# A change to a kernel

A Trainium2 kernel in raw Bass. Each change is traced through the code before it is run; then its result is given, and at the end why.

## The inputs

From the reference program:

~~~python
kernel_name = 'mk_conv_preact_d2_conv_nhwc768_r2_94e408'
~~~

The reference program's inputs, by name, type and shape:

~~~text
x: float32 [4, 32, 32, 384]
L0_conv_in_proj_w: float32 [384, 384]
L0_conv_conv_w: float32 [192, 1, 3, 3]
L0_conv_conv_b: float32 [192]
L0_conv_x_proj_w: float32 [4, 56, 192]
L0_conv_dt_projs_w: float32 [4, 192, 24]
L0_conv_dt_projs_b: float32 [4, 192]
L0_conv_A_logs: float32 [768, 16]
L0_conv_Ds: float32 [768]
L0_conv_out_norm_g: float32 [192]
L0_conv_out_norm_b: float32 [192]
L0_conv_out_proj_w: float32 [384, 192]
L1_conv_w_qkv: float32 [384, 1152]
L1_conv_b_qkv: float32 [1152]
L1_conv_w_proj: float32 [384, 384]
L1_conv_b_proj: float32 [384]
L1_conv_rel_pos_h: float32 [95, 32]
L1_conv_rel_pos_w: float32 [95, 32]
~~~

## The kernel

This version passes the check below. Parts that the changes do not touch are left out, as marked.

~~~python
import math
from contextlib import ExitStack
import concourse.bass as bass
from concourse import mybir
P = 128
B, IMG, C = 4, 32, 384
L = IMG * IMG
CT = C // P
HALF = L // 2
DI, NST, RANK, DIRS = 192, 16, 24, 4
SEQ = DIRS * DI // P
XT = 64
# ... lines 13 to 65 left out
ACT_MID = {("yf", 0): 24, ("sq", 0): 25, ("yf", 1): 28.5, ("sq", 1): 29, ("rstd",): 32.5, ("affine", 0): 35.2,
           ("affine", 1): 35.5, ("rstd2",): 64.5, ("norm", 0): 78, ("norm", 1): 79, ("norm", 2): 79.5}
POOL_FRONT = {("cap", 0): 17, ("u", 0): 21.5, ("cap", 1): 27.5, ("u", 1): 32, ("cap", 3): 54, ("gate", 1): 61,
              ("cap", 2): 65.5, ("gate", 0): 70.5, ("rest",): 84}
# ... lines 70 to 78 stand in the diff
    jobs = [(b + 1, job) for job in due(front if b else first, i)] if b + 1 < B else []
    return jobs + ([(b + 2, job) for job in due(front, i - ITEMS)] if b + 2 < B else [])
def in_order(table):
    return sorted(table, key=table.get)
# ... lines 83 to 87 left out
AX_X = mybir.AxisListType.X
# ... lines 89 to 93 left out
ATT_MATS = {"w_qkv": (3 * P, 3 * C), "cos": (P, L), "sin": (P, L), "head_rows": (NH, C),
            "rel_h": (P, REL * HG), "rel_w": (P, REL * HG), "w_proj": (3 * P, C)}
COLS = {
    "conv_b": 2, "dt_b": SEQ, "a_log": SEQ * NST, "skip": 2 * DIRS,
# ... lines 98 to 107 stand in the diff
    ctx = ExitStack()
    with ctx:
# ... lines 110 to 116 stand in the diff
        for name, (rows, width) in KEPT.items():
            W[name] = sb(name, [min(rows, P), max(rows // P, 1), width])
        COL = {name: sb(name, [P, width]) for name, width in COLS.items()}
        SEL = sb("sel", [3 * 2 * NST, NST, P], BF16)
# ... lines 121 to 134 left out
        PS = ctx.enter_context(nc.psum_tensor("PS", [P, 8 * HALF], F32))
        def banks(k, n=2):
            return PS[:, k * HALF:(k + n) * HALF]
        JOB, C_PSUM, DA, Y_PSUM = banks(0), banks(2), banks(4), banks(6)
# ... lines 139 to 159 left out
        ACC = slots(28, 2)
        W["taps"] = arena[:, 30 * L:32 * L].rearrange("p (k c) -> p k c", k=1)
        XH, EZ = slot(32), slot(38)
        E0, BROWS = XH, XH
        ZS = slots(33, 2)
        XP = slot(35)[:, 0:(IMG // 2 + 2) * IMG]
# ... lines 166 to 187 left out
        RELC = from_mats(30, 2)
# ... lines 189 to 192 left out
        OUT = from_mats(30, 3)
        row_sum = slot(35)[:, L - QB * NH:L].rearrange("p (t h) -> p t h", t=QB)
        RT = from_mats(10)[:, 0, :]
        columns = signal("columns_loaded", unit=16)
        first_mats = signal("first_mats", unit=16)
# ... lines 198 to 211 stand in the diff
        pad_psum, xp_saved = signal("pad_psum"), signal("xp_saved")
        pads_zero = signal("pads_zero")
        z_psum, z_saved, z_gated = signal("z_psum"), signal("z_saved"), signal("z_gated")
        z_stored = signal("z_stored", unit=16)
        taps_loaded = signal("taps_loaded", unit=16)
# ... lines 217 to 221 left out
        bc_hi, bc_rest, bc_mid, bc_last, bc_lo = [signal(f"bc_{k}") for k in ("hi", "rest", "mid", "last", "lo")]
        bcs_loaded, b_stored = signal("bcs_loaded", unit=16), signal("b_stored", unit=16)
        b_loaded = [signal(f"b_loaded_{r}", unit=16) for r in range(R3)]
# ... lines 225 to 231 left out
        xr_loaded, z_loaded = signal("xr_loaded", unit=16), signal("z_loaded", unit=16)
        y_psum, yf_saved = signal("y_psum"), signal("yf_saved")
        sq_ready, var_psum = signal("sq_ready"), signal("var_psum")
        rstd_ready, ys_ready, ya_ready, yg_ready = [
            signal(k) for k in ("rstd_ready", "ys_ready", "ya_ready", "yg_ready")]
        op_psum, x_added = signal("op_psum"), signal("x_added")
# ... lines 238 to 244 stand in the diff
        raw_saved = signal("raw_saved", 4 * GROUPS)
        cos_done = signal("cos_done", 4 * GROUPS)
        sin_done = signal("sin_done", 4 * GROUPS)
        rope_ready = signal("rope_ready", 4 * GROUPS)
# ... lines 249 to 266 left out
        pj_read = signal("pj_read", 2 * CT)
        dve_step = signal("dve_step")
        def steps(eng, sig):
            count = [0]
            def link(ins):
                count[0] += 1
# ... lines 273 to 282 stand in the diff
            return step_banks(s if s < 3 else 2 * s - 2)
        def turned_place(s):
            return step_banks(2 * s + 3)
# ... lines 286 to 309 left out
        block = ctx.enter_context(nc.Block())
        @block.sync
        def _(sp):
            def load_mats(which, sig):
                for name in which:
                    rows = which[name][0]
                    at = W[name][:, :, :] if name in KEPT else W[name]
                    sp.dma_start(at, mats[name].rearrange("(k p) c -> p k c", k=max(rows // P, 1))
# ... lines 318 to 330 stand in the diff
                    sp.dma_start(z_rows[f, 0:P, :], ZS[:, 0, :]).then_inc(z_stored.sem, 16)
                    sp.dma_start(z_rows[f, P:DI, :], ZS[0:XT, 1, :]).then_inc(z_stored.sem, 16)
                elif what == "b_store":
                    sp.wait_ge(b_saved.sem, b_saved.at(f + 1))
                    for g in range(2):
                        sp.dma_start(b_rows[f, 32 * g:32 * g + 32, :], BROWS[64 * g:64 * g + 32, :]
                                     ).then_inc(b_stored.sem, 16)
                else:
                    for part, ready in enumerate((bc_hi, bc_mid, bc_lo)):
                        sp.wait_ge(ready.sem, ready.at(f + 1))
# ... lines 341 to 351 stand in the diff
                    for j, rows in ((0, slice(0, P)), (1, slice(P, DI))):
# ... lines 353 to 365 stand in the diff
                if at >= R3:
                    sp.wait_ge(dbu_ready.sem, dbu_ready.at(at - R3 + 1))
                if i == 0:
                    sp.wait_ge(b_stored.sem, b_stored.at(2 * (b + 1)))
                for rows, order in b_parts(t):
                    row = 32 * (t // 3) + NST * order + n
# ... lines 372 to 378 stand in the diff
            load_mats({"w_in": SCAN_MATS["w_in"]}, first_mats)
            load_mats({"last_taps": KEPT["last_taps"], "taps": SPREAD_MATS["taps"]}, taps_loaded)
            load_mats({name: SCAN_MATS[name] for name in SCAN_MATS if name != "w_in"}, first_mats)
# ... lines 382 to 401 stand in the diff
            for j in range(HG):
# ... lines 403 to 417 stand in the diff
                    return [(QX[0:HD, j, :], q), (QX[2 * HD:3 * HD, j, :], q),
                            (KX[0:HD, j, :], k[:, 0:HALF]), (KX[2 * HD:3 * HD, j, :], k[:, HALF:L]),
                            (QX[HD:2 * HD, j, :], rel), (QX[3 * HD:4 * HD, j, :], rel)]
                for k, (ready, count) in enumerate(((rope_ready, 2), (rope_ready, 4), (rel_saved, 2))):
                    sp.wait_ge(ready.sem, ready.after(b, count))
                    for j in range(HG):
                        for dst, src in operands(0, j)[2 * k:2 * k + 2]:
                            sp.dma_start(dst, src).then_inc(head_loaded[j].sem, 16)
                for g in range(1, GROUPS):
                    sp.wait_ge(rope_ready.sem, rope_ready.after(b, ROPE_FOR[g]))
                    sp.wait_ge(rel_saved.sem, rel_saved.after(b, REL_FOR[g]))
                    for j in range(HG):
# ... lines 430 to 448 stand in the diff
                for k, (lhs, rhs) in enumerate(pairs):
                    last = pe.matmul(dst, lhs, rhs(h), start=(k == 0), stop=(k == len(pairs) - 1))
                return last
            def product(dst, pairs):
                for h in range(2):
                    for k, (lhs, rhs) in enumerate(pairs):
                        last = pe.matmul(dst[:, half(h)], lhs, rhs(h), start=(k == 0), stop=(k == len(pairs) - 1))
# ... lines 456 to 458 left out
            def add_halves(dst, lhs, rhs, start, stop):
                for h in range(2):
                    last = pe.matmul(dst[:, half(h)], lhs, rhs[:, half(h)], start=start, stop=stop,
# ... lines 462 to 471 left out
            xn = [flat(XN[:, k, :]) for k in range(CT)]
            idn, cm = W["ident"][:, 0, :], W["chan_mean"][:, 0, :]
            centre = [W["centre"][:, 0, 0:DI], W["centre"][:, 0, DI:2 * DI], W["turned_centre"][:, 0, :]]
            def convolve(m, j):
# ... lines 476 to 480 left out
                src = (XH, XP)[m].rearrange("p (h w) -> p h w", w=IMG)
                dst = JOB.rearrange("p (h w) -> p h w", w=IMG)
                x0, x1 = max(0, -dx), IMG - max(0, dx)
                for first in range(0, (IMG, IMG // 2)[m], IMG // 2):
# ... lines 485 to 487 left out
                    last = pe.matmul(dst[:, y0:y1, x0:x1], diag, src[:, y0 + dy + m:y1 + dy + m, x0 + dx:x1 + dx],
                                     start=(j == 0), stop=(j == 8), skip_group_check=True)
                return last
            def front(f, what, *args):
# ... lines 492 to 496 left out
                elif what == "xh":
                    k, = args
                    if k == 0:
                        pe.wait_ge(xn_normed.sem, xn_normed.at(f + 1))
                    last = add_halves(JOB, W["w_in"][:, k, 0:P], XN[:, k, :], k == 0, k == CT - 1)
                    if k == CT - 1:
                        last.then_inc(xh_psum.sem, 1)
                elif what == "pad":
                    k, = args
# ... lines 506 to 509 left out
                    for part, row, first_row, n_rows in ((0, 1, 0, 15), (1, 0, 15, 16), (0, 16, 15, 2), (1, 16, 31, 1)):
                        last = pe.matmul(PADDED[XT * part:XT * part + XT, row * IMG:(row + n_rows) * IMG],
                                         W["w_in"][:, k, P:DI], XN[:, k, first_row * IMG:(first_row + n_rows) * IMG],
# ... lines 513 to 515 left out
                elif what == "conv":
                    m, j = args
# ... lines 518 to 530 left out
                elif what == "z":
                    part, k = args
# ... lines 533 to 539 left out
                    last = add_halves(JOB[0:rows, :], W["w_in"][:, k, c0:c0 + rows], XN[:, k, :], k == 0, k == CT - 1)
                    if k == CT - 1:
                        last.then_inc(z_psum.sem, 1)
                else:
                    k, = args
# ... lines 545 to 555 left out
            def mid(m, what, *args):
                if (what, *args) in (("y", 0, 0), ("out", 0)) and m + 1 < B:
                    pe.wait_ge(dt_free.sem, dt_free.at(SEQ * (m + 1) + (3 if what == "y" else 5)))
                if what == "y":
                    j, k = args
                    if k == 0 and j == 0:
                        pe.wait_ge(y_saved.sem, y_saved.at(3 * m + 3))
                    elif k == 0:
                        pe.wait_ge(sq_ready.sem, sq_ready.at(2 * m + 1))
                    if j == 0:
                        last = add_halves(JOB, centre[k][:, 0:P], YSB[:, k, :], k == 0, k == 2)
                    else:
                        last = add_halves(JOB[0:XT, :], centre[k][:, P:DI], YSB[:, k, :], k == 0, k == 2)
                    if k == 2:
                        last.then_inc(y_psum.sem, 1)
                elif what == "var":
                    k, = args
                    if k == 0:
                        pe.wait_ge(sq_ready.sem, sq_ready.at(2 * m + 2))
                        last = add_halves(JOB, cm, sq(m, 0), True, False)
                    else:
                        last = add_halves(JOB, cm[0:XT, :], sq(m, 1)[0:XT, :], False, True)
                        last.then_inc(var_psum.sem, 1)
                elif what == "out":
                    k, = args
                    h, c = divmod(k, CT)
                    if k == 0:
                        pe.wait_ge(yg_ready.sem, yg_ready.at(2 * m + 2))
                    elif k >= 2:
                        pe.wait_ge(x_added.sem, x_added.at(2 * CT * m + k - 1))
                    half_product(banks(k % 2, 1), h, [
                        (W["w_out"][:, 0, c * P:(c + 1) * P], flat(yf(m, 0))),
                        (W["w_out"][0:XT, 1, c * P:(c + 1) * P], flat(yf(m, 1)[0:XT, :]))]).then_inc(op_psum.sem, 1)
                else:
                    pe.wait_ge(x_added.sem, x_added.at(2 * CT * (m + 1)))
                    pe.wait_ge(gn2_stats.sem, gn2_stats.at(m + 1))
                    group_stats(1).then_inc(gn2_psum.sem, 1)
# ... lines 593 to 640 left out
            for job in in_order(PE_FRONT):
                front(0, *job)
# ... lines 643 to 645 left out
            for b in range(B):
                for i in range(ITEMS):
# ... lines 648 to 657 left out
                    for f, job in front_due(PE_FRONT, PE_FIRST, b, i):
                        front(f, *job)
                    if b:
                        for job in due(PE_MID, i):
                            mid(b - 1, *job)
            accumulate(ITEMS * B - 1)
            for job in in_order(PE_MID):
                mid(B - 1, *job)
# ... lines 666 to 676 stand in the diff
                        last.then_inc(v_psum.sem, 1)
                job_saved = {"proj": raw_saved, "rel": rel_saved, "relh": relh_saved}
                def job(phase, m, blocks=()):
                    kind, n = JOBS[phase][m]
# ... lines 681 to 685 left out
                    dst = banks(job_bank(phase, m), 1)
                    if kind == "proj":
# ... lines 688 to 690 left out
                        half_product(dst, h, [(W["w_qkv"][:, k, c0:c0 + P], xn[k]) for k in range(CT)]
                                     ).then_inc(proj_psum.sem, 1)
                    elif kind == "relh":
                        g, h = divmod(n, 2)
                        pe.wait_ge(rope_ready.sem, rope_ready.after(b, (2, 6, 8)[g]))
                        for r in range(IMG // 2):
                            at = h * IMG // 2 + r
                            t, row = divmod(r, HG)
                            last = pe.matmul(dst[IMG * row:IMG * row + IMG, t * P:(t + 1) * P],
# ... lines 700 to 703 left out
                    else:
# ... lines 705 to 707 left out
                        for r in range(lines):
                            at = part * lines + r
                            last = pe.matmul(dst[:, r * groups * IMG:(r + 1) * groups * IMG],
# ... lines 711 to 759 left out
                def late(job):
                    if job[0] == "sums":
# ... lines 762 to 766 left out
                        elif job[1] == 3:
                            pe.wait_ge(pj_read.sem, pj_read.after(b, CT))
# ... lines 769 to 783 left out
                    else:
                        m, h = job[1:]
                        pe.wait_ge(on_ready.sem, on_ready.after(b, norm_count(2, h)))
                        if m:
                            pe.wait_ge(pj_read.sem, pj_read.after(b, m))
# ... lines 789 to 822 left out
                project(2, (0, 1))
                late(("norm", 2, 1))
                weigh(QB * GROUPS - 1, 0, 1)
# ... lines 826 to 832 stand in the diff
            dve.memset(eps[:, :], LN_EPS)
            dve.memset(log_small[:, :], LOG_SMALL)
            dve.memset(less_small[:, :], -SMALL)
            dve.memset(gate_shift[:, :], -1.2 * GATE_Q)
# ... lines 837 to 845 left out
            link_a = steps(dve, dve_a)
            def stats(r, src, k, h):
                return dve.bn_stats(bn[r][:, k, h, :], src[:, k, half(h)])
# ... lines 849 to 858 left out
                link_a(dve.tensor_scalar(g_neg[r][:, :], mean, -1.0, None, ALU.mult))
                link_a(dve.tensor_tensor(g_tmp[r][:, :], g_neg[r][:, :], mean, ALU.mult))
                dve.tensor_tensor(g_tmp[r][:, :], g_tmp[r][:, :], square, ALU.add).then_inc(done.sem, 1)
# ... lines 862 to 869 stand in the diff
                        link_a(last)
                elif what == "moments":
                    group_moments(0, gn1_stats)
                elif what == "var":
                    dve.wait_ge(gn1_psum.sem, gn1_psum.at(f + 1))
                    group_variance(0, gn1_var)
                else:
                    dve.wait_ge(z_gated.sem, z_gated.at(2 * f + 2))
                    dve.wait_ge(bc_hi.sem, bc_hi.at(f + 1))
                    dve.tensor_tensor(REST, JOB, BCP[:, 0, :], ALU.subtract).then_inc(bc_rest.sem, 1)
            def mid(m, what, *args):
                if what == "scale":
                    j, = args
                    rows = slice(0, (P, XT)[j])
                    if j == 0:
                        dve.wait_ge(rstd_ready.sem, rstd_ready.at(m + 1))
                    dve.tensor_tensor(yf(m, j)[rows, :], yf(m, j)[rows, :], JOB[rows, :], ALU.mult
                                      ).then_inc(ys_ready.sem, 1)
# ... lines 888 to 894 stand in the diff
                        dve.tensor_tensor(X[:, c, half(h)], X[:, c, half(h)], banks(k % 2, 1), ALU.add
                                          ).then_inc(x_added.sem, 1)
                    if k:
                        h, c = divmod(k - 1, CT)
                        dve.wait_ge(x_added.sem, x_added.at(2 * CT * m + k))
                        last = stats(1, X, c, h)
                        if k == 2 * CT:
                            link_a(last)
                elif what == "moments":
                    group_moments(1, gn2_stats)
                else:
                    dve.wait_ge(gn2_psum.sem, gn2_psum.at(m + 1))
                    group_variance(1, gn2_var)
# ... lines 908 to 922 left out
            for job in in_order(DVE_FRONT):
                front(0, *job)
# ... lines 925 to 928 left out
            for b in range(B):
                for i in range(ITEMS):
# ... lines 931 to 933 left out
                    for f, job in front_due(DVE_FRONT, DVE_FIRST, b, i):
                        front(f, *job)
                    if b:
                        for job in due(DVE_MID, i):
                            mid(b - 1, *job)
            times_c(ITEMS * B - 1)
# ... lines 940 to 947 stand in the diff
                    if kind == "proj":
                        h, raw = n % 2, RAW[n if n < 4 else n % 2]
                        dve.wait_ge(raw_saved.sem, raw_saved.after(b, n + 1))
                        if n >= 2:
                            dve.wait_ge(rope_ready.sem, rope_ready.after(b, n - 1))
                        dve.tensor_tensor(RT2[0:XT, h, :], raw[XT:P, :], W["sin"][XT:P, 0, half(h)], ALU.mult)
# ... lines 954 to 961 stand in the diff
                                dve.wait_ge(loaded.sem, loaded.after(b, HEAD_DMAS))
                        part, groups, lines = (n, 1, IMG // 2) if n < 2 else (n - 2, 2, IMG // 4)
                        at = slice(part * lines, (part + 1) * lines)
                        dst = RELC[:, 0:groups, :].rearrange("p g (h w) -> p g h w", h=IMG)[:, :, :, at]
                        src = src.rearrange("p (w g h) -> p g h w", g=groups, h=IMG)
                        for g in range(groups):
                            last = dve.tensor_copy(dst[:, g], src[:, g])
                        last.then_inc(rel_saved.sem, 1)
                    elif kind == "relh":
                        g, h = divmod(n, 2)
                        dve.wait_ge(relh_psum.sem, relh_psum.after(b, n + 1))
                        dve.tensor_copy(RELH[g][:, half(h)].rearrange("p (t j k) -> p t j k", j=HG, k=IMG),
                                        src.rearrange("p (t k j) -> p t j k", j=HG, k=IMG)
# ... lines 975 to 982 left out
                def late(job):
# ... lines 984 to 991 left out
                    elif job[0] == "norm":
# ... lines 993 to 995 left out
                        link(dve.tensor_tensor(OT[:, g, half(h)], OT[:, g, half(h)], banks(7, 1), ALU.mult))
                        dve.tensor_scalar(OT[:, g, half(h)], OT[:, g, half(h)], COL["b_qkv"][:, 6 + g:7 + g], None,
                                          ALU.add).then_inc(on_ready.sem, 1)
                    else:
                        m, h = job[1:]
                        if m == 0 and h == 0:
                            dve.wait_ge(x_loaded.sem, x_loaded.after(b, 1))
                        dve.wait_ge(pj_psum.sem, pj_psum.after(b, CT * h + m + 1))
                        dve.scalar_tensor_tensor(out=OUT[:, m, half(h)], in0=banks(7 if h == 0 else m, 1),
                                                 scalar=COL["b_proj"][:, m:m + 1], in1=X[:, m, half(h)],
                                                 op0=ALU.add, op1=ALU.add).then_inc(pj_read.sem, 1)
# ... lines 1007 to 1041 left out
                            invert_sums(0)
                        elif k == STEPS // 2 + 2:
                            invert_sums(1)
                save_turned(STEPS * GROUPS - 2)
# ... lines 1046 to 1052 stand in the diff
            act.wait_ge(prep.sem, 1)
            act.activation(a_neg[:, :], a_neg[:, :], ACT.Exp).then_inc(a_exp, 1)
            act.wait_ge(a_exp, 1)
            act.mul(a_neg[:, :], a_neg[:, :], -1.0).then_inc(prep.sem, 1)
            act.wait_ge(prep.sem, PREPARED_BY - 1)
            act.preload_act_table_set("natural_log_exp_and_others")
            link = steps(act, act_a)
# ... lines 1060 to 1063 left out
            def group_rstd(r, done):
                link(act.activation(g_rstd[r][:, :], g_tmp[r][:, :], ACT.Ln, bias=eps[:, 0:1]))
                link(act.activation(g_rstd[r][:, :], g_rstd[r][:, :], ACT.Exp, scale=-0.5))
# ... lines 1067 to 1070 left out
            def normalise(r, src, k):
                return act.activation(src[:, k, :], src[:, k, :], ACT.Identity, bias=g_bias[r][:, k:k + 1],
                                      scale=g_rstd[r][:, k:k + 1])
# ... lines 1074 to 1080 left out
            def sigmoid(f, which, q):
                src, dst = (ACC[:, 0, :], ACC[:, 1, 0:HALF], ZS[:, 0, :], ZS[0:XT, 1, :])[which], sig_home(which)
                if q == 0:
# ... lines 1084 to 1091 left out
                    act.activation(dst, src, ACT.Exp, scale=-1.0).then_inc(sig_exp.sem, 1)
                elif q == 1:
                    act.wait_ge(sig_capped.sem, sig_capped.at(4 * f + SIGMOIDS.index(which) + 1))
                    link(act.activation(dst, dst, ACT.Ln, bias=one[0:dst.shape[0], 0:1]))
                else:
                    act.activation(dst, dst, ACT.Exp, scale=-1.0).then_inc(sig_ready.sem, 1)
            def copy_u(f, k):
# ... lines 1099 to 1106 left out
                else:
                    for h in range(2):
                        src = ACC[XT * h:XT * h + XT, 1, 0:HALF]
                        if k == 2:
                            act.activation(u1[0:XT, half(h)], src, ACT.Copy)
                        else:
                            last = act.activation(grid(u2[XT:P, :])[:, :, h * (IMG // 2):(h + 1) * (IMG // 2)],
                                                  by_column(src), ACT.Copy)
                    if k == 3:
                        last.then_inc(u_ready.sem, 1)
            def front(f, what, *args):
# ... lines 1118 to 1120 left out
                elif what == "norm":
                    k, = args
                    if k == 0:
                        act.wait_ge(gn1_rstd.sem, gn1_rstd.at(f + 1))
                    last = normalise(0, XN, k)
# ... lines 1126 to 1139 left out
                elif what == "z":
                    part, = args
# ... lines 1142 to 1148 left out
                elif what == "acc":
                    save_conv(f, *args)
                elif what == "sig":
                    sigmoid(f, *args)
                elif what == "ucopy":
                    copy_u(f, *args)
# ... lines 1155 to 1171 left out
            def mid(m, what, *args):
                rows = slice(0, (P, XT)[args[0]]) if args and what != "norm" else None
                if what == "yf":
                    j, = args
                    act.wait_ge(y_psum.sem, y_psum.at(2 * m + j + 1))
                    if j == 0 and m + 1 < B:
                        act.wait_ge(bc_lo.sem, bc_lo.at(m + 2))
                    elif m + 1 < B:
                        act.wait_ge(u_gated.sem, u_gated.at(2 * min(m + 2, B - 1) + 1))
                    act.activation(yf(m, j)[rows, :], JOB[rows, :], ACT.Copy).then_inc(yf_saved.sem, 1)
                elif what == "sq":
                    j, = args
                    act.wait_ge(y_psum.sem, y_psum.at(2 * m + j + 1))
                    if m + 1 < B:
                        act.wait_ge(bcs_loaded.sem, bcs_loaded.at(6 * (m + 2)))
                    act.activation(sq(m, j)[rows, :], JOB[rows, :], ACT.Square).then_inc(sq_ready.sem, 1)
                elif what == "rstd":
                    act.wait_ge(var_psum.sem, var_psum.at(m + 1))
                    link(act.activation(JOB, JOB, ACT.Ln, bias=eps[:, 0:1]))
                    act.activation(JOB, JOB, ACT.Exp, scale=-0.5).then_inc(rstd_ready.sem, 1)
                elif what == "affine":
                    j, = args
                    act.wait_ge(ys_ready.sem, ys_ready.at(2 * m + j + 1))
                    act.activation(yf(m, j)[rows, :], yf(m, j)[rows, :], ACT.Identity, bias=COL["norm_b"][rows, j:j + 1],
                                   scale=COL["norm_g"][rows, j:j + 1]).then_inc(ya_ready.sem, 1)
                elif what == "rstd2":
                    act.wait_ge(gn2_var.sem, gn2_var.at(m + 1))
                    group_rstd(1, gn2_rstd)
                else:
# ... lines 1201 to 1210 stand in the diff
                    act.wait_ge(dt_full.sem, dt_full.at(tile + 1))
                    if tile:
                        act.wait_ge(delta_ready.sem, delta_ready.at(tile))
                    act.activation(SR, JOB, ACT.Relu, bias=COL["dt_b"][:, t:t + 1])
# ... lines 1215 to 1256 left out
            for job in in_order(ACT_FRONT):
                front(0, *job)
            for step in range(SOFT_STEPS):
                soft(0, step)
            for b in range(B):
                for i in range(ITEMS):
# ... lines 1263 to 1269 left out
                    for f, job in front_due(ACT_FRONT, ACT_FIRST, b, i):
                        front(f, *job)
                    if b:
                        for job in due(ACT_MID, i):
                            mid(b - 1, *job)
# ... lines 1275 to 1281 stand in the diff
                def job(phase, m):
                    kind, n = JOBS[phase][m]
                    if kind != "proj":
# ... lines 1285 to 1321 left out
                    if k - 2 in JOB_AT[g]:
                        job(g + 1, JOB_AT[g][k - 2])
                save_turned(STEPS * GROUPS - 3)
# ... lines 1325 to 1331 stand in the diff
                if what == "cap":
                    which, = args
                    pool.wait_ge(sig_exp.sem, sig_exp.at(4 * f + SIGMOIDS.index(which) + 1))
                    pool.tensor_scalar(sig_home(which), sig_home(which), EXP_CAP, None, ALU.min
                                       ).then_inc(sig_capped.sem, 1)
                elif what == "u":
                    m, = args
                    pool.wait_ge(sig_ready.sem, sig_ready.at(4 * f + m + 1))
                    if m == 0:
                        pool.tensor_tensor(U01[:, 0, :], ACC[:, 0, :], sig_home(0), ALU.mult).then_inc(u_gated.sem, 1)
                    else:
                        pool.tensor_tensor(ACC[:, 1, 0:HALF], ACC[:, 1, 0:HALF], sig_home(1), ALU.mult
                                           ).then_inc(u_gated.sem, 1)
                elif what == "rest":
                    pool.wait_ge(bc_mid.sem, bc_mid.at(f + 1))
                    pool.tensor_tensor(REST, REST, BCP[:, 1, :], ALU.subtract).then_inc(bc_last.sem, 1)
                else:
                    part, = args
                    rows = (P, XT)[part]
                    pool.wait_ge(sig_ready.sem, sig_ready.at(4 * f + SIGMOIDS.index(part + 2) + 1))
                    pool.tensor_tensor(ZS[0:rows, part, :], ZS[0:rows, part, :], sig_home(2 + part), ALU.mult
                                       ).then_inc(z_gated.sem, 1)
            def mid(m, what, *args):
                j, = args
                rows = (P, XT)[j]
                if j == 0:
                    pool.wait_ge(z_loaded.sem, z_loaded.at(2 * m + 2))
                pool.wait_ge(ya_ready.sem, ya_ready.at(2 * m + j + 1))
                pool.tensor_tensor(yf(m, j)[0:rows, :], yf(m, j)[0:rows, :], zs(m, j)[0:rows, :], ALU.mult
                                   ).then_inc(yg_ready.sem, 1)
# ... lines 1362 to 1388 left out
            for job in in_order(POOL_FRONT):
                front(0, *job)
# ... lines 1391 to 1393 left out
            for b in range(B):
                for i in range(ITEMS):
# ... lines 1396 to 1401 left out
                    for f, job in front_due(POOL_FRONT, POOL_FIRST, b, i):
                        front(f, *job)
                    if b:
                        for job in due(POOL_MID, i):
                            mid(b - 1, *job)
# ... lines 1407 to 1413 stand in the diff
                    pool.wait_ge(raw_saved.sem, raw_saved.after(b, n + 1))
                    pool.tensor_tensor(RT1[:, h, :], RAW[n if n < 4 else n % 2], W["cos"][:, 0, at], ALU.mult
                                       ).then_inc(cos_done.sem, 1)
                    pool.wait_ge(cos_done.sem, cos_done.after(b, n + 1))
                    pool.wait_ge(sin_done.sem, sin_done.after(b, n + 1))
                    if n in (4, 10):
                        for loaded in head_loaded:
# ... lines 1421 to 1427 stand in the diff
    return [(slice(0, P), 0 if t % 3 == 0 else 1)]
def b_count(at):
    return sum(len(b_parts(TILE_ORDER[k // NST % SEQ])) for k in range(at % R3, at + 1, R3))
def kernel(x, L0_conv_in_proj_w, L0_conv_conv_w, L0_conv_conv_b, L0_conv_x_proj_w, L0_conv_dt_projs_w,
# ... lines 1432 to 1528 left out
    scratch = [nc.dram_tensor(name, shape, F32, kind="Internal").ap() for name, shape in (
        ("b_rows", (B, 4 * NST, L)), ("z_rows", (B, DI, L)), ("x1", (B, C, L)), ("xn2", (B, C, L)))]
# ... lines 1531 to 1534 left out
~~~

## The check

Each version is built for the chip and then run in the instruction-level simulator with its race detector on. The run must end, and the outputs must be finite and agree with the reference within bounds. A version can fail by a data race, a semaphore race, a deadlock, NaN or inf, wrong values, a read of memory that it has not written, or a refusal by the build. The simulator fills memory that was never written with NaN and refuses most reads of bytes that still belong to an earlier tile. The race detector takes semaphore waits and drains, with what follows from them, as order. Queue order serves between TensorE's matmuls and transposes, except in the row-tile case below; on another engine it does not order a compute instruction's write after an earlier compute instruction's read, whatever the distance. It also counts as data races, when nothing orders them, two engines on one PSUM bank and 32-partition quadrant, reads included; two matmuls from different row tiles of one tiling mode into one bank and quadrant; and two Pool instructions in which different Q7 cores both read or both write the same 16 partitions, the cores being counted from each operand's start partition. A wait on an engine's compute instruction covers its earlier compute instructions. Most reads of SBUF or PSUM bytes last written under another tensor's name are refused, padding included.

## Change 1, to the kernel above

~~~diff
--- before.py
+++ after.py
@@ -70,9 +70,10 @@
 POOL_FIRST = {**POOL_FRONT, ("cap", 0): 38, ("u", 0): 46, ("cap", 1): 51, ("u", 1): 60, ("cap", 3): 67,
               ("cap", 2): 68, ("gate", 1): 71.5, ("gate", 0): 76.5}
 POOL_MID = {("gate", 0): 39.5, ("gate", 1): 41}
-SP_FRONT = {("next_x",): 50, ("z_store",): 75, ("b_store",): 80, ("bcs",): 90}
-SP_FIRST = {**SP_FRONT, ("z_store",): 78}
-SP_MID = {("x_load",): 1, ("z_load",): 2, ("x1_store",): 62, ("xn2_store",): 82}
+SP_FRONT = {("next_x", 0): 54, ("next_x", 1): 56, ("next_x", 2): 58, ("z_store",): 79, ("b_store",): 84, ("bcs",): 92}
+SP_FIRST = {**SP_FRONT, ("z_store",): 81}
+SP_MID = {("x_load", 0): 20, ("x_load", 1): 22, ("x_load", 2): 24, ("z_load",): 10, ("x1_store", 0): 65,
+          ("x1_store", 1): 67, ("x1_store", 2): 69, ("xn2_store", 0): 83, ("xn2_store", 1): 86, ("xn2_store", 2): 88}
 def due(table, i):
     return sorted((job for job, at in table.items() if i <= at < i + 1), key=table.get)
 def front_due(front, first, b, i):
@@ -98,10 +99,10 @@
     "norm_g": 2, "norm_b": 2, "b_qkv": 9, "b_proj": 3,
 }
 class Signal:
-    def __init__(self, sem, unit=1):
-        self.sem, self.unit = sem, unit
+    def __init__(self, sem, unit=1, per_image=0):
+        self.sem, self.unit, self.per_image = sem, unit, per_image
     def after(self, b, n):
-        return n * self.unit
+        return (b * self.per_image + n) * self.unit
     def at(self, n):
         return n * self.unit
 def build(nc, x, mats, cols, sel_in, onehot, b_rows, z_rows, x1, xn2, out):
@@ -110,7 +111,7 @@
         def sb(name, shape, dt=F32):
             return ctx.enter_context(nc.sbuf_tensor(name, shape, dt))
         def signal(name, per_image=0, unit=1):
-            return Signal(ctx.enter_context(nc.semaphore(name)), unit)
+            return Signal(ctx.enter_context(nc.semaphore(name)), unit, per_image)
         X = sb("residual", [P, CT, L])
         XN = sb("normed", [P, CT, L])
         W = {}
@@ -198,14 +199,11 @@
         consts = signal("consts_loaded", unit=16)
         prep = signal("consts_prepared")
         a_exp = ctx.enter_context(nc.semaphore("a_exp"))
-        image_done = ctx.enter_context(nc.semaphore("image_done"))
-        clearing = ctx.enter_context(nc.semaphore("clearing"))
-        image_open = ctx.enter_context(nc.semaphore("image_open"))
         out_stored = ctx.enter_context(nc.semaphore("out_stored"))
         normed_loaded = ctx.enter_context(nc.semaphore("normed_loaded"))
         att_loaded = signal("att_loaded", unit=16)
         onehot_loaded = signal("onehot_loaded", unit=16)
-        xn_loaded = signal("xn_loaded", unit=16)
+        xn_loaded = [signal(f"xn_loaded_{k}", unit=16) for k in range(CT)]
         gn1_stats, gn1_psum, gn1_var, gn1_rstd = [signal(f"gn1_{k}") for k in ("stats", "psum", "var", "rstd")]
         xn_normed = signal("xn_normed")
         xh_psum, xh_saved = signal("xh_psum"), signal("xh_saved")
@@ -238,7 +236,7 @@
         gn2_stats, gn2_psum, gn2_var, gn2_rstd = [signal(f"gn2_{k}") for k in ("stats", "psum", "var", "rstd")]
         x1_stored, xn2_ready, xn2_stored = signal("x1_stored", unit=16), signal("xn2_ready"), signal("xn2_stored", unit=16)
         dve_a, act_a = signal("dve_a"), signal("act_a")
-        x_loaded = signal("x_loaded", unit=16)
+        x_loaded = signal("x_loaded", 1, 16)
         v_psum = signal("v_psum", QB)
         v_saved = signal("v_saved", QB)
         proj_psum = signal("proj_psum", 4 * GROUPS)
@@ -273,10 +271,6 @@
                 ins.then_inc(sig.sem, 1)
                 eng.wait_ge(sig.sem, count[0])
             return link
-        per_image = range(x_loaded.sem.num, dve_step.sem.num + 1)
-        def leave_image(eng, b):
-            eng.sem_inc(image_done, 1)
-            eng.wait_ge(image_open, b + 1)
         def step_banks(n):
             return banks((0, 4, 2)[n % 3])
         def scores_place(s):
@@ -318,13 +312,18 @@
                                  ).then_inc(sig.sem, 16)
             def load_image(dst, src, i, sem):
                 sp.dma_start(dst, src[i:i + 1, :, :].rearrange("o (k p) l -> p (o k) l", p=P)).then_inc(sem, 16)
-            def front(f, what):
+            def load_tile(dst, src, i, k, sem):
+                sp.dma_start(dst[:, k, :], src[i, k * P:(k + 1) * P, :]).then_inc(sem, 16)
+            def store_tile(dst, m, k, sem):
+                sp.dma_start(dst[m, k * P:(k + 1) * P, :], X[:, k, :]).then_inc(sem, 16)
+            def front(f, what, *args):
                 if what == "next_x":
+                    k, = args
                     sp.wait_ge(z_psum.sem, z_psum.at(2 * f + 2))
                     if f + 1 < B:
-                        load_image(XN[:, :, :], x, f + 1, xn_loaded.sem)
-                    else:
-                        sp.wait_ge(xn2_stored.sem, xn2_stored.at(1))
+                        load_tile(XN, x, f + 1, k, xn_loaded[k].sem)
+                    elif k == 0:
+                        sp.wait_ge(xn2_stored.sem, xn2_stored.at(CT))
                         load_image(XN[:, :, :], xn2, 0, normed_loaded)
                 elif what == "z_store":
                     sp.wait_ge(z_gated.sem, z_gated.at(2 * f + 2))
@@ -341,11 +340,12 @@
                         for g in range(2):
                             sp.dma_start(BCS[f % 2][32 * part:32 * part + 32, g, :],
                                          BCP[64 * g + 32:64 * g + 64, part, :]).then_inc(bcs_loaded.sem, 16)
-            def mid(m, what):
+            def mid(m, what, *args):
                 if what == "x_load":
-                    if m:
-                        sp.wait_ge(xn2_stored.sem, xn2_stored.at(m))
-                    load_image(X[:, :, :], x, m, xr_loaded.sem)
+                    k, = args
+                    if m and k == 0:
+                        sp.wait_ge(xn2_stored.sem, xn2_stored.at(CT * m))
+                    load_tile(X, x, m, k, xr_loaded.sem)
                 elif what == "z_load":
                     if m + 2 <= B:
                         sp.wait_ge(z_stored.sem, z_stored.at(2 * min(m + 2, B)))
@@ -353,13 +353,13 @@
                         sp.dma_start(zs(m, j)[0:rows.stop - rows.start, :], z_rows[m, rows, :]
                                      ).then_inc(z_loaded.sem, 16)
                 elif what == "x1_store":
-                    sp.wait_ge(x_added.sem, x_added.at(6 * (m + 1)))
-                    sp.dma_start(x1[m:m + 1, :, :].rearrange("o (k p) l -> p (o k) l", p=P), X[:, :, :]
-                                 ).then_inc(x1_stored.sem, 16)
+                    k, = args
+                    sp.wait_ge(x_added.sem, x_added.at(6 * m + CT + k + 1))
+                    store_tile(x1, m, k, x1_stored.sem)
                 else:
-                    sp.wait_ge(xn2_ready.sem, xn2_ready.at(m + 1))
-                    sp.dma_start(xn2[m:m + 1, :, :].rearrange("o (k p) l -> p (o k) l", p=P), X[:, :, :]
-                                 ).then_inc(xn2_stored.sem, 16)
+                    k, = args
+                    sp.wait_ge(xn2_ready.sem, xn2_ready.at(CT * m + k + 1))
+                    store_tile(xn2, m, k, xn2_stored.sem)
             def load_b(b, i):
                 t, n = TILE_ORDER[i // NST], i % NST
                 at = ITEMS * b + i
@@ -372,7 +372,8 @@
                     sp.dma_start(BSB[rows, i % R3, :],
                                  b_rows[b, row:row + 1, :].to_broadcast([rows.stop - rows.start, L])
                                  ).then_inc(b_loaded[i % R3].sem, 16)
-            load_image(XN[:, :, :], x, 0, xn_loaded.sem)
+            for k in range(CT):
+                load_tile(XN, x, 0, k, xn_loaded[k].sem)
             for name in COLS:
                 sp.dma_start(COL[name][:, :], cols[name]).then_inc(columns.sem, 16)
             load_mats({"group_mean": KEPT["group_mean"]}, columns)
@@ -382,20 +383,21 @@
             load_mats({"turned_centre": SPREAD_MATS["turned_centre"]}, consts)
             load_mats({name: KEPT[name] for name in LATER}, consts)
             sp.dma_start(SEL[:, :, :], sel_in).then_inc(consts.sem, 16)
-            for what, in in_order(SP_FRONT):
-                front(0, what)
+            for job in in_order(SP_FRONT):
+                front(0, *job)
             for b in range(B):
                 for i in range(ITEMS):
-                    for f, (what,) in front_due(SP_FRONT, SP_FIRST, b, i):
-                        front(f, what)
+                    for f, job in front_due(SP_FRONT, SP_FIRST, b, i):
+                        front(f, *job)
                     if b:
-                        for what, in due(SP_MID, i):
-                            mid(b - 1, what)
+                        for job in due(SP_MID, i):
+                            mid(b - 1, *job)
                     load_b(b, i)
                     if b + 1 == B and i == 70:
                         sp.wait_ge(op_psum.sem, op_psum.at(2 * CT * (B - 1)))
                         load_mats(ATT_MATS, att_loaded)
-            mid(B - 1, "x_load")
+            for k in range(CT):
+                mid(B - 1, "x_load", k)
             sp.wait_ge(dbu_ready.sem, dbu_ready.at(ITEMS * B))
             mid(B - 1, "z_load")
             sp.wait_ge(acc_done.sem, acc_done.at(ITEMS * B))
@@ -403,15 +405,14 @@
                 for h in range(2):
                     sp.dma_start(KX[64 * h + HD:64 * h + 2 * HD, j, :], onehot[:, h * HALF:(h + 1) * HALF]
                                  ).then_inc(onehot_loaded.sem, 16)
-            mid(B - 1, "x1_store")
-            mid(B - 1, "xn2_store")
-            sp.wait_ge(x1_stored.sem, x1_stored.at(B))
-            sp.wait_ge(xn2_stored.sem, xn2_stored.at(B))
-            sp.sem_inc(out_stored, 2 * 16)
-            with sp.Fori(0, B) as b:
-                sp.wait_ge(out_stored, 2 * 16 * (b + 1))
-                sp.dma_start(X[:, :, :], x1[bass.ds(b, 1), :, :].rearrange("o (k p) l -> p (o k) l", p=P)
-                             ).then_inc(x_loaded.sem, 16)
+            for k in range(CT):
+                mid(B - 1, "x1_store", k)
+            for k in range(CT):
+                mid(B - 1, "xn2_store", k)
+            sp.wait_ge(x1_stored.sem, x1_stored.at(CT * B))
+            sp.wait_ge(xn2_stored.sem, xn2_stored.at(CT * B))
+            for b in range(B):
+                load_image(X[:, :, :], x1, b, x_loaded.sem)
                 def operands(g, j):
                     q, k = QKC[j::HG, PLACE[g, "q"], :], QKC[j::HG, PLACE[g, "k"], :]
                     rel = RELC[j::HG, g // 2, :]
@@ -430,19 +431,14 @@
                         sp.wait_ge(s_psum.sem, s_psum.after(b, STEPS * g - HG + j + 1))
                         for dst, src in operands(g, j):
                             sp.dma_start(dst, src).then_inc(head_loaded[j].sem, 16)
-                sp.dma_start(XN[:, :, :], xn2[bass.ds((b + 1) % B, 1), :, :].rearrange("o (k p) l -> p (o k) l", p=P)
-                             ).then_inc(normed_loaded, 16)
+                if b + 1 < B:
+                    load_image(XN[:, :, :], xn2, b + 1, normed_loaded)
                 for h in range(2):
                     sp.wait_ge(pj_read.sem, pj_read.after(b, CT * (h + 1)))
                     at = slice(h * HALF, (h + 1) * HALF)
-                    sp.dma_start(out[bass.ds(b, 1), :, at].rearrange("o (k p) l -> p (o k) l", p=P), OUT[:, :, at]
+                    sp.dma_start(out[b:b + 1, :, at].rearrange("o (k p) l -> p (o k) l", p=P), OUT[:, :, at]
                                  ).then_inc(out_stored, 16)
-                sp.wait_ge(image_done, 4 * b + 4)
-                sp.sem_inc(clearing, 1)
-                sp.sem_clear(per_image)
-                sp.sem_inc(image_open, 1)
-            sp.wait_ge(out_stored, 2 * 16 * (B + 1))
-            sp.wait_ge(normed_loaded, 16 * (B + 1))
+            sp.wait_ge(out_stored, 2 * 16 * B)
         @block.tensor
         def _(pe):
             def half_product(dst, h, pairs):
@@ -666,11 +662,13 @@
             pe.wait_ge(gn2_var.sem, gn2_var.at(B))
             pe.wait_ge(att_loaded.sem, att_loaded.at(len(ATT_MATS)))
             pe.wait_ge(onehot_loaded.sem, onehot_loaded.at(2 * HG))
-            with pe.Fori(0, B) as b:
+            for b in range(B):
                 pe.wait_ge(normed_loaded, 16 * (b + 1))
                 def value_product(t, k):
                     if t >= 4 and k == 0:
                         pe.wait_ge(v_saved.sem, v_saved.after(b, t - 3))
+                    elif t == 0 and k == 0 and b:
+                        pe.wait_ge(pj_read.sem, pj_read.after(b, 0))
                     last = pe.matmul(banks(t % 4, 1)[:, 0:C], XN[:, k, t * P:(t + 1) * P],
                                      W["w_qkv"][:, k, 2 * C:3 * C], start=(k == 0), stop=(k == CT - 1))
                     if k == CT - 1:
@@ -826,7 +824,6 @@
                 pe.wait_ge(on_ready.sem, on_ready.after(b, 2 * GROUPS))
                 for m in range(CT):
                     project(m, (2,)).then_inc(pj_psum.sem, 1)
-                leave_image(pe, b)
         @block.vector
         def _(dve):
             dve.memset(one[:, :], 1.0)
@@ -862,8 +859,7 @@
             def front(f, what, *args):
                 if what == "stats":
                     k, = args
-                    if k == 0:
-                        dve.wait_ge(xn_loaded.sem, xn_loaded.at(f + 1))
+                    dve.wait_ge(xn_loaded[k].sem, xn_loaded[k].at(f + 1))
                     stats(0, XN, k, 0)
                     last = stats(0, XN, k, 1)
                     if k == CT - 1:
@@ -888,7 +884,7 @@
                 elif what == "add":
                     k, = args
                     if k == 0:
-                        dve.wait_ge(xr_loaded.sem, xr_loaded.at(m + 1))
+                        dve.wait_ge(xr_loaded.sem, xr_loaded.at(CT * (m + 1)))
                     if k < 2 * CT:
                         h, c = divmod(k, CT)
                         dve.wait_ge(op_psum.sem, op_psum.at(2 * CT * m + k + 1))
@@ -940,8 +936,8 @@
             for job in in_order(DVE_MID):
                 mid(B - 1, *job)
             dve.wait_ge(att_loaded.sem, att_loaded.at(len(ATT_MATS)))
-            with dve.Fori(0, B) as b:
-                link = steps(dve, dve_step)
+            link = steps(dve, dve_step)
+            for b in range(B):
                 def job(phase, m):
                     kind, n = JOBS[phase][m]
                     src = banks(job_bank(phase, m), 1)
@@ -954,8 +950,8 @@
                         dve.tensor_tensor(RT2[XT:P, h, :], raw[0:XT, :], W["sin"][0:XT, 0, half(h)], ALU.mult
                                           ).then_inc(sin_done.sem, 1)
                     elif kind == "rel":
-                        if n == 0:
-                            dve.wait_ge(out_stored, 2 * 16 * (b + 1))
+                        if n == 0 and b:
+                            dve.wait_ge(out_stored, 2 * 16 * b)
                         dve.wait_ge(rel_psum.sem, rel_psum.after(b, n + 1))
                         if n == 2:
                             for loaded in head_loaded:
@@ -1046,7 +1042,6 @@
                 invert_sums(2)
                 for job_ in (("sums", 3), ("norm", 2, 1), ("proj", 0, 1), ("proj", 1, 1), ("proj", 2, 1)):
                     late(job_)
-                leave_image(dve, b)
         @block.scalar
         def _(act):
             act.wait_ge(columns.sem, columns.at(N_COLUMNS))
@@ -1201,10 +1196,8 @@
                     k, = args
                     if k == 0:
                         act.wait_ge(gn2_rstd.sem, gn2_rstd.at(m + 1))
-                        act.wait_ge(x1_stored.sem, x1_stored.at(m + 1))
-                    last = normalise(1, X, k)
-                    if k == CT - 1:
-                        last.then_inc(xn2_ready.sem, 1)
+                        act.wait_ge(x1_stored.sem, x1_stored.at(CT * (m + 1)))
+                    normalise(1, X, k).then_inc(xn2_ready.sem, 1)
             def soft(tile, step):
                 t = TILE_ORDER[tile % SEQ]
                 if step == 0:
@@ -1275,7 +1268,7 @@
             save_sums_of_pair(3 * B - 1)
             for job in in_order(ACT_MID):
                 mid(B - 1, *job)
-            with act.Fori(0, B) as b:
+            for b in range(B):
                 def save_v(t):
                     act.wait_ge(v_psum.sem, v_psum.after(b, t + 1))
                     act.activation(V[:, t, :], banks(t % 4, 1)[:, 0:C], ACT.Copy).then_inc(v_saved.sem, 1)
@@ -1325,7 +1318,6 @@
                 save_sums(QB * GROUPS - 2)
                 save_turned(STEPS * GROUPS - 1)
                 save_sums(QB * GROUPS - 1)
-                leave_image(act, b)
         @block.gpsimd
         def _(pool):
             def front(f, what, *args):
@@ -1407,7 +1399,7 @@
             for job in in_order(POOL_MID):
                 mid(B - 1, *job)
             pool.wait_ge(att_loaded.sem, att_loaded.at(len(ATT_MATS)))
-            with pool.Fori(0, B) as b:
+            for b in range(B):
                 for n in range(2 * len(PREPARED)):
                     tensor, h = divmod(n, 2)
                     at = slice(h * HALF, (h + 1) * HALF)
@@ -1421,7 +1413,6 @@
                             pool.wait_ge(loaded.sem, loaded.after(b, HEAD_DMAS * (1 if n == 4 else 2)))
                     pool.tensor_tensor(QKC[:, PLACE[PREPARED[tensor]], at], RT1[:, h, :], RT2[:, h, :], ALU.add
                                        ).then_inc(rope_ready.sem, 1)
-                leave_image(pool, b)
 def b_parts(t):
     if t % 3 == 1:
         return [(slice(0, XT), 0), (slice(XT, P), 1)]
~~~

### Trace

1. Hunks in diff order.
- `SP_FRONT`, `SP_FIRST`, `SP_MID`: `next_x`, `x_load`, `x1_store` and `xn2_store` become three tile jobs each, and most times move later.
- `Signal`, `signal`: `after(b, n)` becomes `(b * per_image + n) * unit`.
- Semaphores: `image_done`, `clearing`, `image_open` go; `xn_loaded` becomes three; `x_loaded` is `signal("x_loaded", 1, 16)`.
- `per_image` range and `leave_image` go, with every call of it.
- SP `front`/`mid`: tile DMAs on XN, X, x1, xn2, with thresholds scaled by CT = 3.
- SP attention loop: Python `range(B)`, no clear, no extra `out_stored` credit, and no load of xn2 after the last image.
- PE: `value_product` waits `pj_read.after(b, 0)` at t = 0.
- DVE: `stats` waits per tile; `add` waits 3(m+1); one `link` for all images; `rel` waits `2 * 16 * b`.
- ACT: `norm` increments `xn2_ready` per tile and waits 3(m+1) `x1_stored`. ACT and Pool loops are unrolled.

2. Are arguments and shapes right? `signal(name, per_image, unit)` calls `Signal(sem, unit, per_image)`, matching the constructor. `x_loaded.after(b, 1)` is 16(b+1), against one DMA of 16 per image. `load_tile` moves `src[i, k*128:(k+1)*128, :]`, [128,1024], into `dst[:, k, :]`, also [128,1024]. `store_tile` mirrors it. `front(f, *job)` passes `("next_x", k)`, and `("z_store",)` passes no extra argument. These fit.

3. Tile loads of XN. At start, k = 0..2 each put 16 on their own semaphore. DVE `stats` k for f waits 16(f+1). The load for f+1 waits `z_psum.at(2 * f + 2)`, so PE has finished its reads of XN by z. ACT writes XN only after `gn1_rstd`, which follows the moments of all three tiles, so all three loads precede it. One DMA per image and tile feeds each semaphore, so no other increment can meet the wait. Closed.

4. The last `next_x`, f = 3: only k = 0 loads xn2 image 0, after `xn2_stored.at(3)` = 48. It runs in block b = 2 at i = 54. Image 0's three stores were issued in block 1 at i = 83, 86, 88; image 1's come in block 2 from 83. Only image 0's increments can therefore make 48. k = 1, 2 do nothing. Closed.

5. X in the scan. `x_load` for m = 1 waits 48 at k = 0, and SP issues k = 1, 2 after that wait. The old contents have been fully stored. `xr_loaded` gets 48 per m and DVE waits 48(m+1), a full count; the Trainium skill's DMA page says only the full count means landed. DVE adds run h-major: tile k's second half is add CT+k, so `x_added` is 6m+3+k+1 when tile k is complete. That is the wait of `x1_store`: 4, 5, 6 for m = 0. ACT then waits all three `x1_stored` before overwriting X, and increments `xn2_ready` to 3m+k+1, which `xn2_store` k awaits. No early store follows from an unfinished half.

6. Could the later times stall SP? x1 stores are issued at 65, 67, 69 and ACT norm sits at 78, 79, 79.5. SP before 69 waits only for `dbu_ready` of items R3 behind, already past on the other engines. xn2 stores at 83, 86, 88 follow the norms. `z_load` at 10 precedes Pool's gate at 39.5; `x_load` ends at 24, and the adds need `out` products, which follow the affine at 35.2 and 35.5. z_store at 79/81 is after gate 0 at 70.5/76.5. Consumers of `b_stored` and `bcs_loaded` ahead of the next block, and the `stats` times, are in omitted lines, so that margin is not shown. `load_b(b, 0)` with `b_stored.at(2*(b+1))` comes in the next block, after 84. No cycle is visible.

7. Attention without the barrier: PSUM. Image b-1 ends with `banks(7 if h == 0 else m, 1)` in banks 0, 1, 2, read by DVE with `pj_read`, 6 per image. For b = 1, `value_product(0, 0)` waits `pj_read.after(1, 0)` = 6; for b = 3, 18. These are the last DVE instructions of the image, and a wait on one covers its earlier ones. ACT's last `save_sums` and `save_turned` feed the sums and norms that DVE consumed before those reads, so bank 3 and the others are drained as well. t = 4 on waits `v_saved.after(b, t - 3)`, that is QB·b+1 upward. Whether this product is the first PE write of the image is in omitted lines.

8. SBUF across images. Does SP overwrite X too soon, now that its `out_stored` wait is gone? The only late reader is `in1=X[:, m, half(h)]`, and SP waited `pj_read.after(b, 6)` before storing the second half of `out`. The next load follows. Closed.

9. OUT and RELC share `from_mats(30)`. DVE at rel n = 0 waits 32b: b = 1 gives 32, both output DMAs of image 0, with the old initial credit of 32 removed from both sides. Image 1's outputs are issued only after image 1's projections, so they cannot fill it. The final wait, 32·4 = 128, equals eight DMAs of 16.

10. RAW, RT1, RT2, QKC, QX, KX. Pool n = 0 of image 1 waits `raw_saved.after(1, 1)` = 13. That needs ACT after a PE projection of image 1. PE by then had run the scores of image 0, which needed the group 2 head loads; those DMAs had waited for the rope results. Thus the readers of QKC, and the cos and sin readers of RAW, are finished. RT2 is safe likewise: rope 11 of the old image precedes the group 2 loads. RT1 half 1 is guarded by Pool's own wait on `cos_done` for n = 0, issued after the old add. SP's group 0 loads wait `rope_ready.after(b, 2)` = 12b+2, which descends from PE work of image b, after all old score matmuls. The per-image counts shown, 12 for four ropes per group and 6 for `pj_read`, match the trips. The declaration of `head_loaded` is omitted; 18 per head would be six DMAs times three groups.

11. XN between images: the load of b+1 follows SP's `s_psum` waits for group 2 and precedes its `pj_read` wait, so PE is not starved. `normed_loaded` reaches 16·4 = 64 with one load from `next_x` and three from the loop; PE waits 16(b+1). No unmatched load remains. `link` on `dve_step` counts on across images, and the semaphore is no longer cleared, so its waits stay exact.

12. Weighing: no printed line gives a race or starvation. The riskiest new access is PE's write of banks 0 to 3 at the start of image b; `pe.wait_ge(pj_read.sem, pj_read.after(b, 0))` closes it. The residual risk lies in omitted per-image counts and schedule times. The forecast is a pass.

Verdict before the run: it passes the check (chance of passing: 82 in 100).

### Result

The version passed the check. It also gave the right result on a Trainium2 chip.

## Why change 1 passed

A near version failed with a semaphore race:

~~~text
SemaphoreRace: DVE (I-17506) waits for semaphore $166 xr_loaded >= 160, which can be met by SP (I-1120) (incremented it to 160) and also by SP (I-1122) (incremented it to 192): on hardware the wait may pass after either.
~~~

From that version to this one:

~~~diff
--- before.py
+++ after.py
@@ -204,5 +204,5 @@
         att_loaded = signal("att_loaded", unit=16)
         onehot_loaded = signal("onehot_loaded", unit=16)
-        xn_loaded = signal("xn_loaded", unit=16)
+        xn_loaded = [signal(f"xn_loaded_{k}", unit=16) for k in range(CT)]
         gn1_stats, gn1_psum, gn1_var, gn1_rstd = [signal(f"gn1_{k}") for k in ("stats", "psum", "var", "rstd")]
         xn_normed = signal("xn_normed")
@@ -322,5 +322,5 @@
                     sp.wait_ge(z_psum.sem, z_psum.at(2 * f + 2))
                     if f + 1 < B:
-                        load_tile(XN, x, f + 1, k, xn_loaded.sem)
+                        load_tile(XN, x, f + 1, k, xn_loaded[k].sem)
                     elif k == 0:
                         sp.wait_ge(xn2_stored.sem, xn2_stored.at(CT))
@@ -374,5 +374,5 @@
                                  ).then_inc(b_loaded[i % R3].sem, 16)
             for k in range(CT):
-                load_tile(XN, x, 0, k, xn_loaded.sem)
+                load_tile(XN, x, 0, k, xn_loaded[k].sem)
             for name in COLS:
                 sp.dma_start(COL[name][:, :], cols[name]).then_inc(columns.sem, 16)
@@ -860,5 +860,5 @@
                 if what == "stats":
                     k, = args
-                    dve.wait_ge(xn_loaded.sem, xn_loaded.at(CT * f + k + 1))
+                    dve.wait_ge(xn_loaded[k].sem, xn_loaded[k].at(f + 1))
                     stats(0, XN, k, 0)
                     last = stats(0, XN, k, 1)
@@ -884,6 +884,6 @@
                 elif what == "add":
                     k, = args
-                    if k < CT:
-                        dve.wait_ge(xr_loaded.sem, xr_loaded.at(CT * m + k + 1))
+                    if k == 0:
+                        dve.wait_ge(xr_loaded.sem, xr_loaded.at(CT * (m + 1)))
                     if k < 2 * CT:
                         h, c = divmod(k, CT)
@@ -1197,5 +1197,5 @@
                     if k == 0:
                         act.wait_ge(gn2_rstd.sem, gn2_rstd.at(m + 1))
-                    act.wait_ge(x1_stored.sem, x1_stored.at(CT * m + k + 1))
+                        act.wait_ge(x1_stored.sem, x1_stored.at(CT * (m + 1)))
                     normalise(1, X, k).then_inc(xn2_ready.sem, 1)
             def soft(tile, step):
~~~

The easiest place to break was `xr_loaded`. `x_load` now sends three tile DMAs of X, all adding 16 to one semaphore, and after the scan loop the three for the last image are issued back to back with no wait between. DVE waits once, at `k == 0`, for `xr_loaded.at(CT * (m + 1))`: 16·12 = 192 for m = 3. Only all of them together reach that.

The near version waited per tile, `xr_loaded.at(CT * m + k + 1)`. For m = 3, k = 0 that is 160, the value the message names, and it says I-1120 and I-1122 can each meet it. The pair is named; that they are two of those three loads is likely.

The rule comes from the message and the skill's DMA page: a DMA's engines finish independently, so with several in flight on one semaphore an intermediate total does not show which has landed. DVE could have added to an unloaded tile.

XN keeps waits per tile, because each tile has its own semaphore, `xn_loaded[k]`. ACT's wait on `x1_stored` became the full count `CT * (m + 1)`. These two were changed with the first; no run of either old form alone is shown.

Across images, `pj_read.after(b, 0)` holds PE until DVE has read the old projections.

The trace in hindsight. The forecast was right. Step 5 decided it: `xr_loaded` gets 48 per image and DVE waits 48(m+1), which is the full count. Step 3 did the same for XN, with one semaphore per tile.

Step 6 is false in "SP before 69 waits only for `dbu_ready`": SP also waits `z_stored` at 10, `xn2_stored` at 20 for m above 0, `z_psum` at 54 to 58, and `x_added` at 65 to 69.

Steps 6, 7 and 10 rested partly on left-out lines: consumer times, the first PE write and bank 3, and the `head_loaded` count. The run ended without a deadlock or race, which settles those doubts for the simulator; the chip gave the right result in the run reported.

To carry over. When one DMA is split into several on one semaphore, check that each wait counts every increment that is ordered neither after the wait nor after the increments it counts; a wait for one piece of several in flight together can take that piece's own semaphore, as `xn_loaded[k]` here, or the full count, as `xr_loaded` here.
